# A change to a kernel

A Trainium2 kernel in raw Bass. Each change is traced through the code before it is run; then its result is given, and at the end why.

## The inputs

From the reference program:

~~~python
kernel_name = 'mk_adaln_attn_ffn_d1_seqx_r8_ce6c6a'
~~~

The reference program's inputs, by name, type and shape:

~~~text
x: float32 [32, 32, 512]
itok_B_0_15: int32 [32]
itok_B_78_3631: int32 [32]
L0_cond_weights: float32 [16, 32, 32]
L0_attn_Wq: float32 [512, 4096]
L0_attn_bq: float32 [4096]
L0_attn_Wk: float32 [512, 4096]
L0_attn_bk: float32 [4096]
L0_attn_Wv: float32 [512, 4096]
L0_attn_bv: float32 [4096]
L0_attn_Wo: float32 [4096, 512]
L0_attn_bo: float32 [512]
L0_attn_gq: float32 [4096]
L0_attn_gk: float32 [4096]
L0_cond2_log_dt: float32 [32]
L0_cond2_C: float32 [32, 64, 2]
L0_cond2_log_A_real: float32 [32, 64]
L0_cond2_A_imag: float32 [32, 64]
L0_cond2_D: float32 [32]
L0_ffn_gate: float32 [8, 16]
L0_ffn_kernel: float32 [512, 512]
L0_ffn_bias: float32 [512]
L0_ffn_lora_A: float32 [16, 32, 512]
L0_ffn_lora_B: float32 [16, 512, 32]
L0_ffn_lora_A_shared: float32 [32, 512]
L0_ffn_lora_B_shared: float32 [512, 32]
~~~

## The kernel

This version passes the check below. Parts that the changes do not touch are left out, as marked.

~~~python
import itertools
from contextlib import ExitStack
import concourse.bass as bass
from concourse import mybir
F32 = mybir.dt.float32
F32R = mybir.dt.float32r
I32 = mybir.dt.int32
ALU = mybir.AluOpType
ACT = mybir.ActivationFunctionType
AX_X = mybir.AxisListType.X
P = 128
BATCH, SEQ, FEAT = 32, 32, 512
TOK = BATCH * SEQ
HEADS, HD = 32, 128
INNER = HEADS * HD
KC = FEAT // P
G = TOK // P
MIX_ORDER = (0, 4, 1, 5, 2, 3, 6, 7)
BPG = P // SEQ
MIXF_ACT = (1, 3, 5, 7)
HALF = TOK // 2
QUAD = 4
NQ = HEADS // QUAD
OCT = 8
PAIR_BANK = (2, 4, 0, 6)
PV_BANK = (2, 3, 4, 5)
O_BANK = (0, 1, 6, 7)
OUT_BANK = (6, 7, 4, 5)
GROUP_ORDER = (3, 0, 1, 2)
GROUP_AT = (0, 2, 4, 6, 1, 3, 5, 7)
UNITS = ((3, 1), (3, 0), (0, 0), (0, 1), (1, 0), (1, 1), (2, 0), (2, 1))
HG = G // 2
NCOND, NLORA, RANK = 16, 16, 32
NSTATE = 64
CL, CA = 32, FEAT // 32
PADL = P + FEAT
RMS_EPS = 1e-6
PI = 3.141592653589793
# ... lines 39 to 41 left out
MAGIC = 12582912.0
PI_F32 = 3.1415925
LN2_HI, LN2_LO = 0.693359375, -2.12194440e-4
EXP_COEFFS = [1 / 5040, 1 / 720, 1 / 120, 1 / 24, 1 / 6, 1 / 2, 1.0, 1.0]
RAW = ("k1", "k2", "q1", "q2", "s1", "s2", "s3", "s4")
W = {n: i - 1 for i, n in enumerate(RAW)}
FIRST = {n: i for i, n in enumerate(RAW[:4])}
KIB = 256
def build_program(nc, x, cond_idx, lengths, cond_w, wq, bq, wk, bk, wv, bv, wo, bo, gq, gk,
# ... lines 51 to 53 left out
    with ctx:
        def sb(name, shape, dt=F32, scope=ctx):
            return scope.enter_context(nc.sbuf_tensor(name, shape, dt))
        def sem(name):
            return ctx.enter_context(nc.semaphore(name))
        def overlay(*lots):
            made = []
            for n, lot in enumerate(lots):
                scope = ctx if n == len(lots) - 1 else ExitStack()
                made.append([sb(name, shape, dt, scope) for name, shape, dt in lot])
                if scope is not ctx:
                    scope.close()
            return made
        psum = ctx.enter_context(nc.psum_tensor("psum", [P, 8 * 512], F32))
        def bank(n, width=512):
            return psum[:, n * 512:n * 512 + width]
        ident = sb("ident", [P, P])
# ... lines 71 to 85 left out
        PARAM = dict(bq=0, bk=1, gq=2, gk=3, bv=4, log_a=5, a_im=6, c_re=7, c_im=8)
        def param(name):
            return params[:, PARAM[name], :]
        def gap(kib):
            return (f"gap{next(gaps)}", [P, int(kib * KIB)], F32)
# ... lines 91 to 111 left out
        (las_nat, las_t, lbs_nat, lbs_t, kzero), (sm_s, turns, prod), (x2_turn,), (y_tok, o_stage) = overlay(
            [("las_nat", [P, KC, 32], F32), ("las_t", [P, KC, RANK], F32),
             ("lbs_nat", [P, KC, RANK], F32), ("lbs_t", [P, KC, 32], F32), ("kzero", [32, P], F32)],
            [("sm_s", [P, OCT, HG, 32], F32), ("turns", [P, 16, 32], F32), ("prod", [P, 16, 32], F32)],
            [("x2_turn", [P, KC, KC, HG, SEQ], F32)],
            [("y_tok", [P, 2, FEAT], F32), ("o_stage", [P, 2, FEAT], F32)])
# ... lines 118 to 120 left out
        ((_, x_nat),
# ... lines 122 to 131 left out
         (acc, at_lo1, wo_lo_a, wo_hi_a, wo_lo_b, wo_hi_b, _, at_hi1, _)) = overlay(
# ... lines 133 to 147 left out
            [gap(16), ("y_lo", [P, KC, BATCH, SEQ], F32R), gap(4), ("fb_rows", [P, FEAT], F32), ("mask", [P, FEAT], F32),
             ("b_hi", [P, G // 2, FEAT], F32R), ("y_t", [P, KC, BATCH, SEQ], F32), ("ffn_lo", [P, KC, FEAT], F32R),
             ("ffn_hi", [P, KC, FEAT], F32R), ("y_hi", [P, KC, BATCH, SEQ], F32R), ("a_all", [P, KC, G, 2 * RANK], F32),
             ("b_all", [P, G // 2, FEAT], F32)],
            [("acc", [P, G, FEAT], F32), ("at_lo1", [P, OCT, HALF], F32R),
# ... lines 153 to 158 left out
        def attn(n):
            return (at_hi0, at_lo0) if n == 0 else (at_hi1, at_lo1)
        def flat2(ap):
            return ap.rearrange("p c n -> p (c n)")
        def value_raw(j, t):
            if j == 2:
                return flat2(ring_raw[(7 * t + j) % 4][:])
            if t == 0 and j == 3:
                return flat2(first_s1[:])
            if t == 0 and j == 5:
                return flat2(wv_raw[:, R_K1])
            return flat2(wv_raw[:, (R_Q1, R_Q2, None, R_K1, R_Q2, R_Q1, R_K2)[j]])
        w_raw, w_hi, w_lo = (w_raw0, w_raw1), (w_hi0, w_hi1), (w_lo0, w_lo1)
        small = sb("small", [P, 16, 32])
        SM = {n: i for i, n in enumerate("log_dt dt ea xr th den rden thx ex t0 t1 er ei nr ni t2".split())}
        SM["cr2"], SM["ci2"] = SM["xr"], SM["th"]
        def sm(name, lo=0, hi=P):
            return small[lo:hi, SM[name], :]
# ... lines 177 to 214 left out
        lora_tr, lora, turned, shared_out, lora_out = (sem(n) for n in ("lora_tr", "lora", "turned", "shared_out", "lora_out"))
        a_in, b_in, fhi_ok, flo_ok, yhi_ok, ylo_ok = (sem(n) for n in ("a_in", "b_in", "fhi_ok", "flo_ok", "yhi_ok", "ylo_ok"))
        mask_ok, x2p_ok, xt_mm = sem("mask_ok"), sem("x2p_ok"), sem("xt_mm")
        x2_turned, x2_moved = sem("x2_turned"), sem("x2_moved")
        conv_mm, y_ok, ax_mm, axhi_ok, axlo_ok, bhi_ok, blo_ok = (
            sem(n) for n in ("conv_mm", "y_ok", "ax_mm", "axhi_ok", "axlo_ok", "bhi_ok", "blo_ok"))
        bias_ok = sem("bias_ok")
        turn_mm, yt_ok = sem("turn_mm"), sem("yt_ok")
        out_mm, out_ok = sem("out_mm"), sem("out_ok")
        out_dma = [sem("out_dma0"), sem("out_dma1")]
        x_rows = x.rearrange("(g p) f -> p g f", p=P)
        out_rows = out.rearrange("(g p) f -> g p f", p=P)
        wqk_cols = [w.rearrange("(c p) n -> p c n", p=P) for w in (wq, wk)]
        wv_cols = wv.rearrange("(c p) n -> p c n", p=P)
        wo_rows = wo.rearrange("(h d) n -> d h n", d=HD)
        def every_partition(ap, n, parts=P):
            return bass.AP(ap.tensor, 0, [[0, parts], [1, n]])
        def repeat(ap, axis, n):
            dims = [list(d) for d in ap.ap]
            dims.insert(axis, [0, n])
            return bass.AP(ap.tensor, ap.offset, dims)
        def backwards(ap):
            dims = [list(d) for d in ap.ap]
            n = dims[-1][1]
            dims[-1] = [-1, n]
            return bass.AP(ap.tensor, ap.offset + n - 1, dims)
        def quadrant(b):
            return slice(32 * b, 32 * b + 32)
        block = ctx.enter_context(nc.Block())
        @block.sync
        def _(sp):
            def load_x(n):
                sp.dma_start(x_nat[:, 2 * n:2 * n + 2, :], x_rows[:, GROUP_AT[2 * n]:GROUP_AT[2 * n] + 3:2, :]).then_inc(x_in[n], 16)
            for n in range(2):
                sp.dma_start(cond_nat[NCOND * n:NCOND * n + NCOND], cond_w.rearrange("n c d -> n (c d)")).then_inc(cond_in, 16)
            load_x(0)
            load_x(2)
            def load_qk(h, slot):
                for m in range(2):
                    sp.dma_start(w_raw[slot][:, 2 - 2 * m:4 - 2 * m, :].rearrange("p b (c n) -> p (b c) n", n=HD),
                                 wqk_cols[m][:, :, bass.ds(h * HD, HD)]).then_inc(w_in[slot], 16)
            load_qk(0, 0)
            load_x(1)
            load_x(3)
            load_qk(1, 1)
            sp.dma_start(small[:, SM["log_dt"], :], every_partition(log_dt, 32)).then_inc(misc_in, 16)
            sp.dma_start(len_row_i[:], bass.AP(lengths.tensor, 0, [[0, BPG], [1, BATCH], [1, 1]])).then_inc(misc_in, 16)
            sp.wait_ge(d_zero, 1)
            for q in range(4):
                sp.dma_start(d_rows[32 * q + CA - 1:32 * q + CA, :],
                             bass.AP(ssm_d.tensor, 8 * q, [[0, 1], [1, 8]])).then_inc(misc_in, 16)
            sp.dma_start(gate_b[:].rearrange("p b n -> p (b n)"), every_partition(gate, G * NLORA)).then_inc(gate_in, 16)
            sp.dma_start(lbs_nat[:], lora_bs.rearrange("(c p) r -> p c r", p=P)).then_inc(lbs_in, 16)
# ... lines 268 to 283 left out
            def load_v(t, block):
                cols = (2 * t + block // 2) * 512
                k = slice(2 * (block % 2), 2 * (block % 2) + 2)
                sp.dma_start(wv_raw[:, block], wv_cols[:, k, cols:cols + 512]).then_inc(wv_in[block], 16)
            def spill(t, part, done, groups=slice(0, HG)):
                sp.dma_start(v_scr[t, :, part, 512 * groups.start:512 * groups.stop],
                             v_sb[:, part, groups, :].rearrange("p g n -> p (g n)")).then_inc(done, 16)
            def load_o(m, part):
                quad = 2 * GROUP_ORDER[m] + part
                tile = (wo_raw_a, wo_raw_b)[part]
                sp.dma_start(tile[:], wo_rows[:, quad * QUAD:quad * QUAD + QUAD, :]).then_inc(wo_in[part], 16)
            def load_unit(n):
                group, half = UNITS[n]
                sp.wait_ge(pv_mm, OCT * n)
                sp.dma_start(v_sb[:, 0:2].rearrange("p b g n -> p b (g n)"),
                             v_scr[group, :, 2 * half:2 * half + 2]).then_inc(vu_in, 16)
# ... lines 300 to 302 left out
            for t in range(3):
# ... lines 304 to 321 left out
                for pair in range(2):
                    sp.wait_ge(vc21_ok, 2 * t + pair + 1)
                    spill(t, V_K1, vk1_out[pair], slice(2 * pair, 2 * pair + 2))
            sp.wait_ge(vp_mm, 2 * 25)
            load_o(0, 0)
# ... lines 327 to 337 left out
            def next_weights(n):
                sp.wait_ge(wo_half, n + 1)
                load_o(n // 2 + 1, 0)
                sp.wait_ge(wo_mm, HG * n + HG)
                load_o(n // 2 + 1, 1)
# ... lines 343 to 356 left out
            sp.wait_ge(kpad_out, 80)
            sp.dma_start(toep1[:], bass.AP(kpad.tensor, 16 * PADL, [[1, P], [PADL, 16], [1, 512]])).then_inc(toep_in1, 16)
            load_unit(5)
            load_unit(6)
# ... lines 361 to 363 left out
            sp.wait_ge(soft, 6 * 7 + 1)
            sp.dma_start(toep0[:], bass.AP(kpad.tensor, 0, [[1, P], [PADL, 16], [1, 512]])).then_inc(toep_in0, 16)
            for c in range(KC):
                for q in range(4):
# ... lines 368 to 376 left out
            for k in range(2):
                lo = 2 * RANK * k
                sp.dma_start(b_all[lo:lo + RANK], bass.AP(bs_scr.tensor, 0, [[FEAT, RANK], [0, G // 2], [1, FEAT]])).then_inc(b_in, 16)
                sp.dma_start(b_all[lo + RANK:lo + 2 * RANK], b_scr.rearrange("r (j k) o -> k r j o", k=2)[k]).then_inc(b_in, 16)
            sp.wait_ge(wo_mm, HG * 8)
# ... lines 382 to 388 left out
        def _(pool):
# ... lines 390 to 395 left out
            pool.wait_ge(sel_const, 1)
            gp.memset(ident[:], 0.0).then_inc(const_ok, 1)
            pool.wait_ge(const_ok, 2)
            gp.affine_select(out=ident[:], in_=ident[:], compare_op=ALU.not_equal, fill=1.0, base=0,
# ... lines 400 to 402 left out
                def part(name):
                    return w_raw[slot][:, W[name] + 1, :]
# ... lines 405 to 416 left out
            def token_sums(n):
                b11, b12, b21, b22 = (mix_f[:, chunks, HALF * i + P * n:HALF * i + P * n + P]
                                      for chunks in (slice(0, 2), slice(2, 4)) for i in range(2))
                pool.wait_ge(mixf_ok, (1, 2, 4)[n])
                pool.wait_ge(mixhi_ok, 2 * n + 2)
                gp.tensor_tensor(b11, b12, b11, ALU.subtract).then_inc(t_ok, 1)
                pool.wait_ge(t_ok, 4 * n + 1)
                gp.tensor_tensor(b12, b22, b12, ALU.subtract).then_inc(t_ok, 1)
                pool.wait_ge(t_ok, 4 * n + 2)
                gp.tensor_tensor(b22, b22, b11, ALU.subtract).then_inc(t_ok, 1)
                pool.wait_ge(t_ok, 4 * n + 3)
                gp.tensor_tensor(b21, b21, b22, ALU.subtract).then_inc(t_ok, 1)
# ... lines 429 to 438 left out
            def step(ins):
                count[0] += 1
                ins.then_inc(ssm, 1)
                pool.wait_ge(ssm, count[0])
# ... lines 443 to 449 left out
            def exp_reduce(x, k, poly):
                step(gp.tensor_scalar(x, x, 88.0, -87.0, ALU.min, ALU.max))
                step(gp.tensor_scalar(k, x, 1.4426950408889634, None, ALU.mult))
                step(gp.tensor_scalar(k, k, MAGIC, None, ALU.add))
                step(gp.tensor_scalar(k, k, -MAGIC, None, ALU.add))
                for part in (LN2_HI, LN2_LO):
                    step(gp.tensor_scalar(poly, k, -part, None, ALU.mult))
                    step(gp.tensor_tensor(x, x, poly, ALU.add))
            def exp_series(x, poly):
                step(gp.tensor_scalar(poly, x, EXP_COEFFS[0], EXP_COEFFS[1], ALU.mult, ALU.add))
                for coeff in EXP_COEFFS[2:5]:
                    step(gp.tensor_tensor(poly, poly, x, ALU.mult))
                    step(gp.tensor_scalar(poly, poly, coeff, None, ALU.add))
            def exp_result(x, k, poly):
                for coeff in EXP_COEFFS[5:]:
                    step(gp.tensor_tensor(poly, poly, x, ALU.mult))
                    step(gp.tensor_scalar(poly, poly, coeff, None, ALU.add))
                step(gp.tensor_scalar(k, k, 127.0, None, ALU.add))
                step(gp.tensor_scalar(k.bitcast(I32), k, 8388608.0, None, ALU.mult))
                step(gp.tensor_tensor(x, poly, k, ALU.mult))
# ... lines 470 to 546 left out
            def exponents(a, b):
                ex = expo[:, a:b, :]
                step(gp.tensor_tensor(ex, repeat(mult[:, a:b], 2, 32), repeat(sm("xr"), 1, b - a), ALU.mult))
                step(gp.tensor_scalar(ex, ex, 88.0, -87.0, ALU.min, ALU.max))
# ... lines 551 to 655 left out
            pool.wait_ge(mask_ok, 1)
            gp.tensor_scalar(mask[:], mask[:], len_col[:, 0:1], None, ALU.is_lt).then_inc(mask_ok, 1)
            pool.wait_ge(bias_in, 16)
            for g in range(G):
# ... lines 660 to 665 left out
        def _(pe):
            mm = nc.tensor.matmul
            def product3(out, terms, close=True, fresh=True):
                last = None
                for n, (lh, ll, rh, rl) in enumerate(terms):
                    mm(out, lh, rh, start=(fresh and n == 0), stop=False)
                    mm(out, lh, rl, start=False, stop=False)
                    last = mm(out, ll, rh, start=False, stop=(close and n == len(terms) - 1))
                return last
            def spin(n, tile, to):
                for _ in range(n):
                    mm(bank(to, P), tile, tile, start=True, stop=True)
# ... lines 678 to 706 left out
            def product(n, block, slot, hi, lo, chunks, tok):
                last = None
                for i, c in enumerate(chunks):
                    wh = w_hi[slot][:, W[block], HD * i:HD * i + HD]
                    wl = w_lo[slot][:, W[block], HD * i:HD * i + HD]
                    mm(bank(n), wh, hi[:, c, tok], start=(i == 0), stop=False)
                    mm(bank(n), wh, lo[:, c, tok], start=False, stop=False)
                    last = mm(bank(n), wl, hi[:, c, tok], start=False, stop=(i == 1))
                return last
            def p1(slot):
                product(0, "q1", slot, mix_hi, mix_lo, K1, TOK1).then_inc(p1_mm, 1)
            def p2(slot):
                product(5, "q2", slot, mix_hi, mix_lo, K2, TOK1).then_inc(p2_mm, 1)
            def p3(slot):
                product(3, "s4", slot, mix_hi, mix_lo, K2, TOK2).then_inc(p3_mm, 1)
            def p4(slot):
                product(1, "k2", slot, t_hi, t_lo, K2, TOK1).then_inc(p4_mm, 1)
            def p5(slot):
                product(2, "s1", slot, t_hi, t_lo, K1, TOK1).then_inc(p5_mm, 1)
            def p6(slot):
                product(1, "s2", slot, t_hi, t_lo, K2, TOK2).then_inc(p6_mm, 1)
            def p7(slot):
                product(4, "s3", slot, t_hi, t_lo, K1, TOK2).then_inc(p7_mm, 1)
# ... lines 730 to 776 left out
            def first_head(n, which, tok):
                last = None
                for c in range(KC):
                    block = FIRST[which + ("1" if c < 2 else "2")]
                    wh = w_hi[0][:, block, HD * (c % 2):HD * (c % 2) + HD]
                    wl = w_lo[0][:, block, HD * (c % 2):HD * (c % 2) + HD]
                    mm(bank(n), wh, mix_hi[:, c, tok], start=(c == 0), stop=False)
                    mm(bank(n), wh, mix_lo[:, c, tok], start=False, stop=False)
                    last = mm(bank(n), wl, mix_hi[:, c, tok], start=False, stop=(c == KC - 1))
                return last
# ... lines 787 to 798 left out
            VALUE = ((mix_hi, mix_lo, K1, 0), (mix_hi, mix_lo, K2, 0), (t_hi, t_lo, K2, 1), (t_hi, t_lo, K1, 0),
                     (mix_hi, mix_lo, K2, 1), (t_hi, t_lo, K1, 1), (t_hi, t_lo, K2, 0))
            def value_pair(t, j, pair):
                hi, lo, chunks, half = VALUE[j]
                slot = (7 * t + j) % 4
                b = PAIR_BANK[(14 * t + 2 * j + pair) % 4]
                for n in range(2):
                    g = HG * half + 2 * pair + n
                    last = product3(bank(b + n), [(hi[:, c, P * g:P * g + P], lo[:, c, P * g:P * g + P],
                                                   ring_hi[slot][:, i, :], ring_lo[slot][:, i, :])
                                                  for i, c in enumerate(chunks)])
                last.then_inc(vp_mm, 1)
# ... lines 811 to 863 left out
            def attend(n):
# ... lines 865 to 874 left out
                for u in range(OCT):
                    part = (1 if u < QUAD else 0) + (2 if n == 0 else 0)
                    cols = slice(HD * (u % QUAD), HD * (u % QUAD) + HD)
                    if not (n == 0 and u < 4):
                        pe.wait_ge(alo_ok, OCT * n + (u - 3))
                    if n == 1 and u == 2:
                        pe.wait_ge(kern_ok, 1)
                    for g in range(HG):
                        last = mm(bank(PV_BANK[u % 4])[:, P * g:P * g + P], v_sb[:, part, g, cols], p_blocks[:, u, g, :],
                                  start=True, stop=True)
                    last.then_inc(pv_mm, 1)
            def project_first(n):
# ... lines 887 to 889 left out
                for g in range(HG):
                    if n == 0:
                        pe.wait_ge(vc21_ok, 8)
                    else:
                        pe.wait_ge(acc_ok, HG * (n - 1) + g + 1)
                    tok = slice(P * g, P * g + P)
                    for h in range(QUAD):
                        mm(bank(O_BANK[g]), at_hi[:, h, tok], wo_hi_a[:, h, :], start=(h == 0), stop=False)
# ... lines 898 to 900 left out
            def project_second(n, g):
                at_hi, at_lo = attn(n)
                pe.wait_ge(wolo_ok, 2 * (n // 2) + 2)
                pe.wait_ge(alo_ok, OCT * n + OCT)
                tok = slice(P * g, P * g + P)
                for h in range(QUAD):
                    mm(bank(O_BANK[g]), at_hi[:, QUAD + h, tok], wo_hi_b[:, h, :], start=False, stop=False)
                    mm(bank(O_BANK[g]), at_hi[:, QUAD + h, tok], wo_lo_b[:, h, :], start=False, stop=False)
                    last = mm(bank(O_BANK[g]), at_lo[:, QUAD + h, tok], wo_hi_b[:, h, :], start=False, stop=(h == QUAD - 1))
                last.then_inc(wo_mm, 1)
            def kern():
                pe.wait_ge(tab_ok, 1)
                pe.wait_ge(alo_ok, OCT)
                for h in range(SEQ):
                    i, q = h // 4, h % 4
                    last = mm(bank(4)[32 * q:32 * q + CA, CL * i:CL * i + CL], u_tab[:, :, 8 * q + i],
                              expo[:, 0:CL, 8 * q + i], start=True, stop=True, tile_position=(0, 32 * q))
                last.then_inc(kern_mm, 1)
# ... lines 919 to 925 left out
            def transpose_x2(g, part=range(KC), to=None):
                for c in part:
                    last = nc.tensor.transpose(bank(PV_BANK[g % 4] if to is None else to)[:, P * c:P * c + P], acc[:, g, P * c:P * c + P], ident[:, :])
                last.then_inc(xt_mm, 1)
            attend(7)
# ... lines 931 to 947 left out
            def convolve(u):
                if u == 0:
                    pe.wait_ge(toep_in0, 16)
                if u == 4:
                    pe.wait_ge(toep_in1, 16)
                if u >= 2:
                    pe.wait_ge(y_ok, u - 1)
                toep = toep0 if u < 4 else toep1
                for c in range(KC):
                    for q in range(BPG):
                        ch = 4 * u + q
                        last = mm(bank(2 + u % 2)[quadrant(q), P * c:FEAT], x2p[:, c, :, :, ch].rearrange("p g b -> p (g b)"),
                                  backwards(toep[:, ch % 16, P * c:FEAT]), start=(c == 0), stop=(c == KC - 1),
                                  tile_position=(0, 32 * q))
                last.then_inc(conv_mm, 1)
            def turn(u):
                pe.wait_ge(y_ok, u + 1)
                if u >= 2:
                    pe.wait_ge(ylo_ok, u - 1)
                    pe.wait_ge(yt_ok, u - 1)
                for c in range(KC):
                    last = nc.tensor.transpose(bank(4 + u % 2)[:, P * c:P * c + P], y_tok[:, u % 2, P * c:P * c + P],
                                               ident[:, :])
                last.then_inc(turn_mm, 1)
            spin(2, ident[:, :], 7)
            pe.wait_ge(x2_moved, 16 * BPG * KC)
            pe.wait_ge(x2p_ok, HG + 1)
            convolve(0)
            for u in range(1, 8):
                convolve(u)
                turn(u - 1)
            turn(7)
            pe.wait_ge(yt_ok, 8)
            pe.wait_ge(a_in, 16)
            for j in range(G // 2):
                for c in range(KC):
                    for k in range(2):
                        g = 2 * j + k
                        last = mm(bank(0)[2 * RANK * k:2 * RANK * k + 2 * RANK, P * j:P * j + P], a_all[:, c, g, :],
                                  y_t[:, c, BPG * g:BPG * g + BPG, :], start=(c == 0), stop=(c == KC - 1),
                                  tile_position=(0, 64 * k))
            last.then_inc(ax_mm, 1)
            pe.wait_ge(ylo_ok, 8)
            pe.wait_ge(yhi_ok, 8)
            pe.wait_ge(fhi_ok, 1)
            pe.wait_ge(flo_ok, 1)
            def feed_forward(g, first):
                batches = slice(BPG * g, BPG * g + BPG)
                return product3(bank(OUT_BANK[g % 4]), [(y_hi[:, c, batches, :], y_lo[:, c, batches, :], ffn_hi[:, c, :], ffn_lo[:, c, :])
                                                        for c in range(KC)], close=not first, fresh=first)
            def low_rank_up(j, first):
                for n, (left, right) in enumerate(((ax_hi, b_hi), (ax_hi, b_lo), (ax_lo, b_hi))):
                    for k in range(2):
                        rows = slice(2 * RANK * k, 2 * RANK * k + 2 * RANK)
                        last = mm(bank(OUT_BANK[(2 * j + k) % 4]), left[rows, 2 * j + k, :], right[rows, j, :],
                                  start=(first and n == 0), stop=(not first and n == 2), tile_position=(2 * RANK * k, 0))
                        if not first and n == 2:
                            last.then_inc(out_mm, 1)
            feed_forward(0, True)
            feed_forward(1, True)
            pe.wait_ge(axlo_ok, 2)
            pe.wait_ge(blo_ok, 1)
            low_rank_up(0, False)
            for j in range(1, G // 2):
                if j >= 2:
# ... lines 1013 to 1017 left out
        def _(act):
            sc = nc.scalar
            spacer = act.alloc_register("spacer")
            def here(index):
                if isinstance(index, int):
                    return index
                act.reg_mov(spacer, index)
                return act.snap(spacer, min_val=0, max_val=HEADS - 1)
            act.dma_start(cond_i[:], every_partition(cond_idx, BATCH, NCOND)).then_inc(cond_in, 16)
            act.wait_ge(probe_ok, 1)
            sc.activation(probe[:], probe[:], ACT.Copy).then_inc(probe_done, 1)
            act.dma_start(prm_nat[:, 9, :], ssm_c.rearrange("h n two -> h (n two)")).then_inc(c_in, 16)
            for n, v in enumerate((bq, bk, gq, gk, bv)):
# ... lines 1031 to 1034 left out
            def split_hi(slot, lo, hi):
                return sc.activation(w_hi[slot][:, lo:hi, :].rearrange("p b n -> p (b n)"),
                                     w_raw[slot][:, lo + 1:hi + 1, :].rearrange("p b n -> p (b n)"), ACT.Copy)
            def mix_out(n):
                tok = slice(P * MIX_ORDER[n], P * MIX_ORDER[n] + P)
                act.wait_ge(mix_mm, n + 1)
                src = bank(2 + n % 6).rearrange("p (c t) -> p c t", c=KC)
                if n in MIXF_ACT:
                    sc.activation(mix_f[:, :, tok], src, ACT.Copy)
                sc.activation(mix_hi[:, :, tok], src, ACT.Copy).then_inc(mixhi_ok, 1)
            for n in range(2):
                mix_out(n)
            act.wait_ge(w_in[0], 32)
            sc.activation(w_hi[0][:, 0:4, :].rearrange("p b n -> p (b n)"),
                          w_raw[0][:, 0:4, :].rearrange("p b n -> p (b n)"), ACT.Copy).then_inc(whi0_ok, 1)
            for n in range(2, G):
                mix_out(n)
            act.wait_ge(prm_mm, 1)
            sc.activation(params[:].rearrange("p n h -> p (n h)"), bank(1, 288), ACT.Copy).then_inc(prm_ok, 1)
            act.wait_ge(w_in[1], 32)
            split_hi(1, 0, 3).then_inc(whi1_ok, 1)
            act.wait_ge(prm_ok, 1)
            def bias(name, h):
                return params[:, PARAM[name], bass.ds(here(h), 1)]
            def halves(n):
                return slice(HALF * n, HALF * n + HALF)
            def t_hi_out(n):
                chunks, tok = ((slice(0, 2), 0), (slice(0, 2), 1), (slice(2, 4), 1), (slice(2, 4), 0))[n]
                act.wait_ge(t_ok, 9 + n)
                act.wait_ge(t3_ok, n + 1)
                sc.activation(t_hi[:, chunks, halves(tok)], mix_f[:, chunks, halves(tok)], ACT.Copy).then_inc(thi_ok, 1)
            def extract(h):
                act.wait_ge(s_mm, h + 1)
                dst = scores[:].rearrange("p h g k -> p (h g k)")[:, bass.ds(here(h) * (G * 32), G * 32)]
                sc.activation(dst, bank(6, G * 32), ACT.Copy).then_inc(s_ok, 1)
            def first_out(which, tok, n, product_done, vector, done):
                act.wait_ge(product_done, 1)
                sc.activation(qk_sb[:, 0, which, halves(tok)], bank(n), ACT.Identity, bias=bias(vector, 0)).then_inc(done, 1)
            def square_k(h, slot):
                if isinstance(h, int) and h == 0:
                    act.wait_ge(p1_ok, 1)
                    act.wait_ge(c22_ok, 1)
                    out = sumsq[:, 1, :]
                else:
                    act.wait_ge(c21_ok, h)
                    out = sq[:, 1, :]
                    if not (isinstance(h, int) and h == 1):
                        act.wait_ge(k_sum, h - 1)
                sc.activation(out, qk_sb[:, slot, 1, :], ACT.Square).then_inc(k_sq, 1)
            def split_next(h, slot):
                if isinstance(h, int) and h == 0:
                    act.wait_ge(ws_start, 4)
                    split_hi(1, 3, 7).then_inc(whi_ok, 1)
                else:
                    act.wait_ge(ws_ok, h * 4)
                    if isinstance(h, int) and h == 1:
                        act.wait_ge(p7_mm, 1)
                    else:
                        act.wait_ge(p4_mm, h - 1)
                    split_hi(1 - slot, 0, 7).then_inc(whi_ok, 1)
            def split_value(jj):
# ... lines 1096 to 1107 left out
                else:
                    act.wait_ge(vp_mm, 2 * (jj - 3))
                sc.activation(flat2(ring_hi[jj % 4][:]), value_raw(j, t), ACT.Copy).then_inc(wvhi_ok, 1)
            def head(h, slot, last_head=False):
                first = isinstance(h, int) and h == 0
# ... lines 1113 to 1155 left out
            def value_first(t, pair):
                act.wait_ge(vp_mm, 14 * t + pair + 1)
                if t > 0:
                    act.wait_ge(vk1_out[pair], 16 * t)
                b = PAIR_BANK[(14 * t + pair) % 4]
                sc.activation(v_sb[:, V_K1, 2 * pair:2 * pair + 2, :].rearrange("p g n -> p (g n)"), bank(b, 1024),
                              ACT.Copy).then_inc(v1_ok, 1)
            def exp_scores(n):
                act.wait_ge(soft, n * 6 + 3)
                sc.activation(sm_s[:], sm_s[:], ACT.Exp).then_inc(e_ok, 1)
            def attn_out(n):
                at_hi = attn(n)[0]
                for u in range(OCT):
                    act.wait_ge(pv_mm, OCT * n + u + 1)
                    h = OCT * UNITS[n][0] + u
                    sc.activation(at_hi[:, u, :], bank(PV_BANK[u % 4]), ACT.Identity,
                                  bias=params[:, PARAM["bv"], h:h + 1]).then_inc(ahi_ok, 1)
            def split_o(m, part):
                hi, raw = ((wo_hi_a, wo_raw_a), (wo_hi_b, wo_raw_b))[part]
                act.wait_ge(wo_in[part], m * 16 + 16)
                if m == 0:
                    act.wait_ge(vp_mm, 2 * (26 + 2 * part))
                sc.activation(hi[:].rearrange("p h n -> p (h n)"), raw[:].rearrange("p h n -> p (h n)"),
                              ACT.Copy).then_inc(wohi_ok, 1)
            def tables():
                act.wait_ge(ang_ok, 1)
                sc.activation(sm("thx"), sm("xr"), ACT.Tanh, scale=0.5).then_inc(fn_ok, 1)
                sc.activation(ang[:], ang[:], ACT.Sin).then_inc(fn_ok, 1)
                sc.activation(expo[:], expo[:], ACT.Exp).then_inc(fn_ok, 1)
# ... lines 1185 to 1195 left out
            for i in range(1, 28):
# ... lines 1197 to 1206 left out
                if i == 24:
                    act.wait_ge(const_ok, 3)
                    act.wait_ge(wvlo_ok, 28)
                    sc.activation(p_blocks[:].rearrange("p h g q -> p (h g) q"), repeat(ident[:], 1, OCT * HG), ACT.Copy,
                                  scale=0.0).then_inc(blocks_zero, 1)
                    tables()
            split_o(0, 0)
            def kern_out():
                act.wait_ge(kern_mm, 1)
                act.wait_ge(acc_set, G)
                for q in range(4):
                    rows = slice(32 * q, 32 * q + CA)
                    last = sc.activation(k_sb[rows].rearrange("a h c -> a (h c)"), bank(4, 8 * CL)[rows, :], ACT.Copy)
                last.then_inc(kern_ok, 1)
            for n in range(8):
# ... lines 1222 to 1227 left out
                    kern_out()
                if n % 2 == 1 and n < 7:
                    split_o(n // 2 + 1, 0)
                if 3 <= n < 6:
                    exp_scores(n + 2)
            act.wait_ge(x2_turned, HG)
            for b in range(BPG):
                for k in range(KC):
                    act.dma_start(x2p[quadrant(k)].rearrange("p c (g e) b s -> p e b (c g) s", e=2)[:, 0, b],
                                  x2_turn[quadrant(b), k].rearrange("p c g s -> p (c g) s")).then_inc(x2_moved, 16)
            def x2_out(n, g, part=slice(0, KC), at=None):
                act.wait_ge(xt_mm, n)
                sc.activation(x2p[:, part, GROUP_AT[g], :, :],
                              bank(PV_BANK[g % 4] if at is None else at).rearrange("p (c b s) -> p c b s", c=KC, b=BPG)[:, part], ACT.Copy).then_inc(x2p_ok, 1)
            for n in range(1, 4):
                x2_out(n, n + 3)
            x2_out(4, 7, slice(0, 2))
            x2_out(5, 7, slice(2, 4), PV_BANK[0])
            act.wait_ge(ffn_in, 16)
            sc.activation(ffn_hi[:].rearrange("p c n -> p (c n)"), ffn_raw[:].rearrange("p c n -> p (c n)"),
                          ACT.Copy).then_inc(fhi_ok, 1)
            for u in range(8):
                act.wait_ge(turn_mm, u + 1)
                part = slice(4 * u, 4 * u + 4)
                turned = bank(4 + u % 2).rearrange("p (c s b) -> p c b s", c=KC, s=4)
                if u < 7:
                    sc.activation(y_hi[:, :, :, part], turned, ACT.Copy).then_inc(yhi_ok, 1)
                    sc.activation(y_t[:, :, :, part], turned, ACT.Copy).then_inc(yt_ok, 1)
                else:
                    sc.activation(y_t[:, :, :, part], turned, ACT.Copy).then_inc(yt_ok, 1)
                    sc.activation(y_hi[:, :, :, part], turned, ACT.Copy).then_inc(yhi_ok, 1)
                if u == 3:
                    act.wait_ge(b_in, 64)
                    sc.activation(b_hi[:].rearrange("p j n -> p (j n)"), b_all[:].rearrange("p j n -> p (j n)"),
                                  ACT.Copy).then_inc(bhi_ok, 1)
            def half_groups(tile, k):
                return tile[2 * RANK * k:2 * RANK * k + 2 * RANK].rearrange("p (j k) t -> p k j t", k=2)[:, k]
            def low_rank(k):
                return bank(0)[2 * RANK * k:2 * RANK * k + 2 * RANK, :].rearrange("p (j t) -> p j t", j=G // 2)
            act.wait_ge(ax_mm, 1)
            for k in range(2):
                sc.activation(half_groups(ax_hi, k), low_rank(k), ACT.Copy).then_inc(axhi_ok, 1)
        @block.vector
        def _(dve):
            v = nc.vector
            v.memset(cond_f[:], -1.0).then_inc(zero_ok, 1)
            v.memset(cond_nat[64:P], 0.0).then_inc(fill_ok, 1)
            v.memset(cond_nat[32:64], 0.0).then_inc(fill_ok, 1)
            dve.wait_ge(zero_ok, 1)
            dve.wait_ge(cond_in, 48)
            own = cond_f[0:NCOND].rearrange("n q b -> n (q b)")
            own = bass.AP(own.tensor, own.offset, [list(own.ap[0]), [BATCH + 1, BPG], [BPG, G]])
            v.tensor_copy(own, cond_i[:].rearrange("n (g q) -> n q g", q=BPG)).then_inc(condf_ok, 1)
            dve.wait_ge(condf_ok, 1)
            dve.wait_ge(sel_const, 1)
            v.tensor_scalar(onehot[:], cond_f[:], cond_no[:, 0:1], None, ALU.is_equal).then_inc(hot_ok, 1)
            def split_lo(h, slot):
                dve.wait_ge(whi_ok, h)
                v.tensor_tensor(w_lo[slot][:].rearrange("p b n -> p (b n)"),
                                w_raw[slot][:, 1:8, :].rearrange("p b n -> p (b n)"),
                                w_hi[slot][:].rearrange("p b n -> p (b n)").bitcast(F32), ALU.subtract).then_inc(wlo_ok, 1)
# ... lines 1289 to 1293 left out
            def second_lo(a, b, slot=1):
                return v.tensor_tensor(w_lo[slot][:, a:b, :].rearrange("p b n -> p (b n)"),
                                       w_raw[slot][:, a + 1:b + 1, :].rearrange("p b n -> p (b n)"),
                                       w_hi[slot][:, a:b, :].rearrange("p b n -> p (b n)").bitcast(F32), ALU.subtract)
            def mix_out(n):
                tok = slice(P * MIX_ORDER[n], P * MIX_ORDER[n] + P)
                src = bank(2 + n % 6).rearrange("p (c t) -> p c t", c=KC)
                dve.wait_ge(mixhi_ok, n + 1)
                v.tensor_tensor(mix_lo[:, :, tok], src, mix_hi[:, :, tok].bitcast(F32), ALU.subtract).then_inc(mixlo_ok, 1)
            def mix_whole(n):
                tok = slice(P * MIX_ORDER[n], P * MIX_ORDER[n] + P)
                v.tensor_copy(mix_f[:, :, tok], bank(2 + n % 6).rearrange("p (c t) -> p c t", c=KC)).then_inc(mixf_ok, 1)
            mix_out(0)
# ... lines 1307 to 1319 left out
            b11, b12, b21, b22 = (mix_f[:, chunks, HALF * i + P * 3:HALF * i + P * 4]
                                  for chunks in (slice(0, 2), slice(2, 4)) for i in range(2))
            dve.wait_ge(mixf_ok, 4)
            v.tensor_tensor(b11, b12, b11, ALU.subtract).then_inc(t3_ok, 1)
# ... lines 1324 to 1329 left out
            def halves(n):
                return slice(HALF * n, HALF * n + HALF)
            CH1, CH2 = slice(0, 2), slice(2, 4)
            def t_low(n):
                chunks, tok = ((CH1, 0), (CH1, 1), (CH2, 1), (CH2, 0))[n]
                dve.wait_ge(thi_ok, n + 1)
                v.tensor_tensor(t_lo[:, chunks, halves(tok)], mix_f[:, chunks, halves(tok)],
                                t_hi[:, chunks, halves(tok)].bitcast(F32), ALU.subtract).then_inc(tlo_ok, 1)
            def post(n, h, slot):
                q1, q2 = (qk_sb[:, slot, 0, halves(i)] for i in range(2))
                k1, k2 = (qk_sb[:, slot, 1, halves(i)] for i in range(2))
                if n == "c11":
                    dve.wait_ge(p1_ok, h + 1)
                    dve.wait_ge(p2_mm, h + 1)
                    v.scalar_tensor_tensor(q1, bank(5), dqk[:, bass.ds(h, 1)], k1, ALU.add, ALU.add).then_inc(c11_ok, 1)
                elif n == "u2":
                    dve.wait_ge(c11_ok, h + 1)
                    dve.wait_ge(p6_mm, h)
                    v.tensor_tensor(k1, bank(1), k1, ALU.add).then_inc(u2_ok, 1)
                elif n == "u4":
                    dve.wait_ge(u2_ok, h)
                    dve.wait_ge(p5_mm, h)
# ... lines 1352 to 1367 left out
            def add_squares(m, h, done, total):
                dve.wait_ge(done, h + 1)
                if not (isinstance(h, int) and h == 1):
                    dve.wait_ge(total, h - 1)
                v.tensor_tensor(sumsq[:, m, :], sumsq[:, m, :], sq[:, m, :], ALU.add).then_inc(total, 1)
            def split_value(jj):
                t, j = jj // 7, jj % 7
                dve.wait_ge(wvhi_ok, jj + 1)
                if j == 2:
                    dve.wait_ge(vs_ok, 4 * t + 4)
                v.tensor_tensor(flat2(ring_lo[jj % 4][:]), value_raw(j, t), flat2(ring_hi[jj % 4][:]).bitcast(F32),
                                ALU.subtract).then_inc(wvlo_ok, 1)
# ... lines 1380 to 1422 left out
                def part(n):
                    return v_sb[:, n, 2 * pair:2 * pair + 2, :].rearrange("p g n -> p (g n)")
# ... lines 1425 to 1453 left out
            def norms():
                dve.wait_ge(vk_mm, 1)
                dve.wait_ge(vq_mm, 1)
                v.tensor_scalar(var_k[:].rearrange("p g k -> p (g k)"), bank(7, G * SEQ), 1.0 / INNER, RMS_EPS,
                                ALU.mult, ALU.add).then_inc(var_ok, 1)
                v.tensor_scalar(var_q[:], bank(7)[:, G * SEQ:G * SEQ + G], 1.0 / INNER, RMS_EPS, ALU.mult, ALU.add).then_inc(var_ok, 1)
                dve.wait_ge(var_ok, 2)
                v.scalar_tensor_tensor(inv_norm[:], var_k[:], float(HD), repeat(var_q[:], 2, 32),
                                       ALU.mult, ALU.mult).then_inc(norm, 1)
# ... lines 1463 to 1475 left out
            def flat(tile):
                return tile[:].rearrange("p h g k -> p (h g) k")
            def soft_max(n):
                if n > 0:
                    dve.wait_ge(p_ok, n)
                group, half = UNITS[n]
                heads = scores[:, OCT * group:OCT * group + OCT, HG * half:HG * half + HG, :]
                v.tensor_tensor(sm_s[:].rearrange("p h g k -> p h (g k)"), heads.rearrange("p h g k -> p h (g k)"),
                                repeat(inv_norm[:, HG * half:HG * half + HG, :].rearrange("p g k -> p (g k)"), 1, OCT),
                                ALU.mult).then_inc(soft, 1)
                dve.wait_ge(soft, n * 6 + 1)
                v.tensor_reduce(row_max[:], flat(sm_s), AX_X, ALU.max).then_inc(soft, 1)
                dve.wait_ge(soft, n * 6 + 2)
                v.tensor_tensor(flat(sm_s), flat(sm_s), repeat(row_max[:], 2, 32), ALU.subtract).then_inc(soft, 1)
            def soft_norm(n):
                dve.wait_ge(e_ok, n + 1)
                v.tensor_reduce(row_sum[:], flat(sm_s), AX_X, ALU.add).then_inc(soft, 1)
                dve.wait_ge(soft, n * 6 + 4)
                v.reciprocal(row_inv[:], row_sum[:]).then_inc(soft, 1)
                dve.wait_ge(soft, n * 6 + 5)
                v.tensor_tensor(flat(sm_s), flat(sm_s), repeat(row_inv[:], 2, 32), ALU.mult).then_inc(soft, 1)
            def spread(n):
                dve.wait_ge(soft, n * 6 + 6)
                if n == 0:
                    dve.wait_ge(blocks_zero, 1)
                else:
                    dve.wait_ge(pv_mm, OCT * n)
                for b in range(BPG):
                    last = v.transpose(p_blocks[quadrant(b), :, :, quadrant(b)].rearrange("p h g q -> p (h g) q"),
                                       sm_s[quadrant(b)].rearrange("p h g k -> p (h g) k"))
                last.then_inc(p_ok, 1)
            def split_o(m, part):
                hi, lo, raw = ((wo_hi_a, wo_lo_a, wo_raw_a), (wo_hi_b, wo_lo_b, wo_raw_b))[part]
                dve.wait_ge(wohi_ok, 2 * m + part + 1)
                v.tensor_tensor(lo[:].rearrange("p h n -> p (h n)"), raw[:].rearrange("p h n -> p (h n)"),
                                hi[:].rearrange("p h n -> p (h n)").bitcast(F32), ALU.subtract).then_inc(wolo_ok, 1)
# ... lines 1512 to 1531 left out
            def attn_out(n, heads=range(OCT)):
                at_hi, at_lo = attn(n)
                for u in heads:
                    h = OCT * UNITS[n][0] + u
                    dve.wait_ge(ahi_ok, OCT * n + u + 1)
                    v.scalar_tensor_tensor(at_lo[:, u, :], bank(PV_BANK[u % 4]), params[:, PARAM["bv"], h:h + 1],
                                           at_hi[:, u, :].bitcast(F32), ALU.add, ALU.subtract).then_inc(alo_ok, 1)
            def accumulate(n, groups):
                group, half = UNITS[n]
                for g in groups:
                    dve.wait_ge(wo_mm, HG * n + g + 1)
                    if n < 2:
                        dve.wait_ge(acc_set, HG * n + HG)
                    else:
                        before = (0, 0, 1, 0, 2, 3, 4, 5)[n]
                        dve.wait_ge(acc_ok, HG * before + g + 1)
                    at = HG * half + g
                    v.tensor_tensor(acc[:, at, :], bank(O_BANK[g]), acc[:, at, :], ALU.add).then_inc(acc_ok, 1)
# ... lines 1550 to 1570 left out
            for n in range(3, 8):
# ... lines 1572 to 1582 left out
                if n < 6:
# ... lines 1584 to 1586 left out
                    accumulate(n, (2, 3))
                elif n == 6:
                    for g in range(HG):
                        accumulate(n, (g,))
# ... lines 1591 to 1593 left out
                        if g == 1:
                            dve.wait_ge(lora, 2 * (2 * NLORA - 1))
                            v.transpose(a_turn[:].rearrange("p g c r -> p (g c) r"),
                                        a_sum[:].rearrange("p g (c f) -> p (g c) f", f=32)).then_inc(turned, 1)
                        if g == 2:
                            v.transpose(b_turn[:].rearrange("p g c o -> p (g c) o"),
                                        b_sum[:].rearrange("p g c r -> p (g c) r")).then_inc(turned, 1)
                else:
                    accumulate(n, (0, 1, 2))
            for half in range(2):
                cols = slice(256 * half, 256 * half + 256)
                if half == 0:
                    dve.wait_ge(wo_mm, HG * 8)
                    dve.wait_ge(acc_ok, HG * 6)
                v.tensor_tensor(acc[:, 7, cols], bank(O_BANK[3])[:, cols], acc[:, 7, cols], ALU.add).then_inc(acc_ok, 1)
            dve.wait_ge(fhi_ok, 1)
            v.tensor_tensor(ffn_lo[:].rearrange("p c n -> p (c n)"), ffn_raw[:].rearrange("p c n -> p (c n)"),
                            ffn_hi[:].rearrange("p c n -> p (c n)").bitcast(F32), ALU.subtract).then_inc(flo_ok, 1)
            dve.wait_ge(mask_ok, 2)
            def y_low(u):
                dve.wait_ge(yhi_ok, u + 1)
                dve.wait_ge(yt_ok, u + 1)
                part = slice(4 * u, 4 * u + 4)
                v.tensor_tensor(y_lo[:, :, :, part], bank(4 + u % 2).rearrange("p (c s b) -> p c b s", c=KC, s=4),
                                y_hi[:, :, :, part].bitcast(F32), ALU.subtract).then_inc(ylo_ok, 1)
            for u in range(8):
                dve.wait_ge(conv_mm, u + 1)
                if u >= 2:
                    dve.wait_ge(turn_mm, u - 1)
                v.tensor_tensor(y_tok[:, u % 2, :], bank(2 + u % 2), mask[:], ALU.mult).then_inc(y_ok, 1)
                if u >= 1:
                    y_low(u - 1)
                if u == 5:
                    dve.wait_ge(bhi_ok, 1)
                    v.tensor_tensor(b_lo[:].rearrange("p j n -> p (j n)"), b_all[:].rearrange("p j n -> p (j n)"),
                                    b_hi[:].rearrange("p j n -> p (j n)").bitcast(F32), ALU.subtract).then_inc(blo_ok, 1)
            y_low(7)
            for k in range(2):
                rows = slice(2 * RANK * k, 2 * RANK * k + 2 * RANK)
                dve.wait_ge(axhi_ok, k + 1)
                v.tensor_tensor(ax_lo[rows].rearrange("p (j k) t -> p k j t", k=2)[:, k],
                                bank(0)[rows, :].rearrange("p (j t) -> p j t", j=G // 2),
                                ax_hi[rows].rearrange("p (j k) t -> p k j t", k=2)[:, k].bitcast(F32),
                                ALU.subtract).then_inc(axlo_ok, 1)
            dve.wait_ge(bias_ok, G)
            for g in range(G):
                dve.wait_ge(out_mm, g + 1)
                if g >= 2:
                    dve.wait_ge(out_dma[g % 2], 16 * (g // 2))
                v.tensor_tensor(o_stage[:, g % 2, :], bank(OUT_BANK[g % 4]), acc[:, GROUP_AT.index(g), :], ALU.add).then_inc(out_ok, 1)
_INS = [("x", "x", (TOK, FEAT), F32), ("cond_idx", "itok_B_0_15", (BATCH,), I32),
        ("lengths", "itok_B_78_3631", (BATCH,), I32), ("cond_w", "L0_cond_weights", (NCOND, 32, 32), F32),
        ("wq", "L0_attn_Wq", (FEAT, INNER), F32), ("bq", "L0_attn_bq", (INNER,), F32),
        ("wk", "L0_attn_Wk", (FEAT, INNER), F32), ("bk", "L0_attn_bk", (INNER,), F32),
        ("wv", "L0_attn_Wv", (FEAT, INNER), F32), ("bv", "L0_attn_bv", (INNER,), F32),
        ("wo", "L0_attn_Wo", (INNER, FEAT), F32), ("bo", "L0_attn_bo", (FEAT,), F32),
        ("gq", "L0_attn_gq", (INNER,), F32), ("gk", "L0_attn_gk", (INNER,), F32),
        ("log_dt", "L0_cond2_log_dt", (SEQ,), F32), ("ssm_c", "L0_cond2_C", (SEQ, NSTATE, 2), F32),
# ... lines 1652 to 1656 left out
def kernel(**inputs):
# ... lines 1658 to 1662 left out
    for name, key, shape, dt in _INS:
        arrays[f"in_{name}"] = np.ascontiguousarray(inputs[key]).reshape(shape)
        args[name] = nc.dram_tensor(f"in_{name}", shape, dt, kind="ExternalInput").ap()
    for name, shape in (("a_scr", (P, KC, G, 2 * RANK)), ("b_scr", (RANK, G, FEAT)), ("bs_scr", (RANK, FEAT))):
        args[name] = nc.dram_tensor(f"{name}_dram", shape, F32, kind="Internal").ap()
    args["v_scr"] = nc.dram_tensor("v_scr_dram", (3, P, 4, HG * 512), F32, kind="Internal").ap()
    args["kpad"] = nc.dram_tensor("kpad_dram", (SEQ, PADL), F32, kind="Internal").ap()
    args["out"] = nc.dram_tensor("out_dram", (TOK, FEAT), F32, kind="ExternalOutput").ap()
# ... lines 1671 to 1674 left out
~~~

## The check

Each version is built for the chip and then run in the instruction-level simulator with its race detector on. The run must end, and the outputs must be finite and agree with the reference within bounds. A version can fail by a data race, a semaphore race, a deadlock, NaN or inf, wrong values, a read of memory that it has not written, or a refusal by the build. The simulator fills memory that was never written with NaN and refuses most reads of bytes that still belong to an earlier tile. The race detector takes semaphore waits and drains, with what follows from them, as order. Queue order serves between TensorE's matmuls and transposes, except in the row-tile case below; on another engine it does not order a compute instruction's write after an earlier compute instruction's read, whatever the distance. It also counts as data races, when nothing orders them, two engines on one PSUM bank and 32-partition quadrant, reads included; two matmuls from different row tiles of one tiling mode into one bank and quadrant; and two Pool instructions in which different Q7 cores both read or both write the same 16 partitions, the cores being counted from each operand's start partition. A wait on an engine's compute instruction covers its earlier compute instructions. Most reads of SBUF or PSUM bytes last written under another tensor's name are refused, padding included.

## Change 1, to the kernel above

~~~diff
--- before.py
+++ after.py
@@ -238,6 +238,8 @@
             n = dims[-1][1]
             dims[-1] = [-1, n]
             return bass.AP(ap.tensor, ap.offset + n - 1, dims)
+        def last_turned(n):
+            return bank(1 if n else 5)[:, 256 * n:256 * n + 256].rearrange("p (c s b) -> p c b s", c=2, s=4)
         def quadrant(b):
             return slice(32 * b, 32 * b + 32)
         block = ctx.enter_context(nc.Block())
@@ -966,8 +968,12 @@
                     pe.wait_ge(ylo_ok, u - 1)
                     pe.wait_ge(yt_ok, u - 1)
                 for c in range(KC):
-                    last = nc.tensor.transpose(bank(4 + u % 2)[:, P * c:P * c + P], y_tok[:, u % 2, P * c:P * c + P],
-                                               ident[:, :])
+                    if u == 7 and c == 2:
+                        pe.wait_ge(y_ok, 9)
+                    last = nc.tensor.transpose(bank((4 + u % 2) if u < 7 or c < 2 else 1)[:, P * c:P * c + P],
+                                               y_tok[:, u % 2, P * c:P * c + P], ident[:, :])
+                    if u == 7 and c == 1:
+                        last.then_inc(turn_mm, 1)
                 last.then_inc(turn_mm, 1)
             spin(2, ident[:, :], 7)
             pe.wait_ge(x2_moved, 16 * BPG * KC)
@@ -981,14 +987,16 @@
             pe.wait_ge(a_in, 16)
             for j in range(G // 2):
                 for c in range(KC):
+                    if j == 0 and c == 2:
+                        pe.wait_ge(yt_ok, 9)
                     for k in range(2):
                         g = 2 * j + k
                         last = mm(bank(0)[2 * RANK * k:2 * RANK * k + 2 * RANK, P * j:P * j + P], a_all[:, c, g, :],
                                   y_t[:, c, BPG * g:BPG * g + BPG, :], start=(c == 0), stop=(c == KC - 1),
                                   tile_position=(0, 64 * k))
             last.then_inc(ax_mm, 1)
-            pe.wait_ge(ylo_ok, 8)
-            pe.wait_ge(yhi_ok, 8)
+            pe.wait_ge(ylo_ok, 9)
+            pe.wait_ge(yhi_ok, 9)
             pe.wait_ge(fhi_ok, 1)
             pe.wait_ge(flo_ok, 1)
             def feed_forward(g, first):
@@ -1246,16 +1254,21 @@
             act.wait_ge(ffn_in, 16)
             sc.activation(ffn_hi[:].rearrange("p c n -> p (c n)"), ffn_raw[:].rearrange("p c n -> p (c n)"),
                           ACT.Copy).then_inc(fhi_ok, 1)
-            for u in range(8):
+            for u in range(7):
                 act.wait_ge(turn_mm, u + 1)
                 part = slice(4 * u, 4 * u + 4)
                 turned = bank(4 + u % 2).rearrange("p (c s b) -> p c b s", c=KC, s=4)
-                if u < 7:
+                if u < 6:
                     sc.activation(y_hi[:, :, :, part], turned, ACT.Copy).then_inc(yhi_ok, 1)
                     sc.activation(y_t[:, :, :, part], turned, ACT.Copy).then_inc(yt_ok, 1)
-                else:
+                elif u == 6:
                     sc.activation(y_t[:, :, :, part], turned, ACT.Copy).then_inc(yt_ok, 1)
+                    for n in range(2):
+                        act.wait_ge(turn_mm, 8 + n)
+                        sc.activation(y_t[:, 2 * n:2 * n + 2, :, 28:32], last_turned(n), ACT.Copy).then_inc(yt_ok, 1)
                     sc.activation(y_hi[:, :, :, part], turned, ACT.Copy).then_inc(yhi_ok, 1)
+                    for n in range(2):
+                        sc.activation(y_hi[:, 2 * n:2 * n + 2, :, 28:32], last_turned(n), ACT.Copy).then_inc(yhi_ok, 1)
                 if u == 3:
                     act.wait_ge(b_in, 64)
                     sc.activation(b_hi[:].rearrange("p j n -> p (j n)"), b_all[:].rearrange("p j n -> p (j n)"),
@@ -1612,7 +1625,6 @@
             dve.wait_ge(mask_ok, 2)
             def y_low(u):
                 dve.wait_ge(yhi_ok, u + 1)
-                dve.wait_ge(yt_ok, u + 1)
                 part = slice(4 * u, 4 * u + 4)
                 v.tensor_tensor(y_lo[:, :, :, part], bank(4 + u % 2).rearrange("p (c s b) -> p c b s", c=KC, s=4),
                                 y_hi[:, :, :, part].bitcast(F32), ALU.subtract).then_inc(ylo_ok, 1)
@@ -1620,14 +1632,18 @@
                 dve.wait_ge(conv_mm, u + 1)
                 if u >= 2:
                     dve.wait_ge(turn_mm, u - 1)
-                v.tensor_tensor(y_tok[:, u % 2, :], bank(2 + u % 2), mask[:], ALU.mult).then_inc(y_ok, 1)
+                for cols in (slice(0, FEAT),) if u < 7 else (slice(0, 256), slice(256, FEAT)):
+                    v.tensor_tensor(y_tok[:, u % 2, cols], bank(2 + u % 2)[:, cols], mask[:, cols], ALU.mult).then_inc(y_ok, 1)
                 if u >= 1:
                     y_low(u - 1)
                 if u == 5:
                     dve.wait_ge(bhi_ok, 1)
                     v.tensor_tensor(b_lo[:].rearrange("p j n -> p (j n)"), b_all[:].rearrange("p j n -> p (j n)"),
                                     b_hi[:].rearrange("p j n -> p (j n)").bitcast(F32), ALU.subtract).then_inc(blo_ok, 1)
-            y_low(7)
+            for n in range(2):
+                dve.wait_ge(yhi_ok, 8 + n)
+                v.tensor_tensor(y_lo[:, 2 * n:2 * n + 2, :, 28:32], last_turned(n),
+                                y_hi[:, 2 * n:2 * n + 2, :, 28:32].bitcast(F32), ALU.subtract).then_inc(ylo_ok, 1)
             for k in range(2):
                 rows = slice(2 * RANK * k, 2 * RANK * k + 2 * RANK)
                 dve.wait_ge(axhi_ok, k + 1)
~~~

### Trace

**Step 1. The hunks in order.**
- `last_turned(n)`: n=0 names bank 5 columns 0–255, n=1 names bank 1 columns 256–511, each viewed as c=2, s=4, b=32.
- `turn(7)`: chunks 0, 1 go to bank 5 and chunks 2, 3 to bank 1. There is a new wait `y_ok, 9` at c == 2 and an extra `turn_mm` increment after c == 1.
- Low-rank product: `yt_ok, 8` stays, and `yt_ok, 9` is added at j == 0, c == 2. The feed-forward waits become `ylo_ok, 9` and `yhi_ok, 9`.
- ACT loop: 7 trips. Trips 0–5 do y_hi then y_t. Trip 6 does y_t(6), two half y_t copies for unit 7, y_hi(6), then two half y_hi copies.
- DVE `y_low`: `dve.wait_ge(yt_ok, u + 1)` is removed.
- DVE loop: the `y_tok` product of u=7 is split into two column halves, each incrementing `y_ok`. `y_low(7)` becomes two halves waiting `yhi_ok, 8 + n`.

**Step 2. Does `last_turned` name what the PE wrote?** For u=7, 4 + u % 2 = 5, and c=0, 1 write bank 5 columns 0–127 and 128–255. That is `last_turned(0)`. The chunks c=2, 3 write bank 1 columns 256–383 and 384–511, which is `256 * n:256 * n + 256` for n=1. The 256 columns split as 2 × 4 × 32, and the destination `y_t[:, 2n:2n+2, :, 28:32]` is (2, 32, 4). The view order p c b s agrees, so shapes and addresses match.

**Step 3. Is bank 1 free for `turn(7)`?** O_BANK = (0, 1, 6, 7), so bank 1 held the projection of g=1. Its last printed reader is DVE `accumulate(7, (0, 1, 2))`, issued before any y_tok product. The PE waits `y_ok, 9` before writing bank 1, and a wait on a DVE instruction covers the earlier ones. The x2 copies shown use PV_BANK, banks 2–5. Some lines between are left out. On the printed lines, `pe.wait_ge(y_ok, 9)` closes it.

**Step 4. Semaphore counts and a possible cycle.** `y_ok`: u=0..6 give 7, and the halves of u=7 give 8 and 9. `turn(7)` opens with `y_ok, 8`, which covers columns 0–255, exactly what c=0, 1 read; the wait for 9 covers the rest. `turn_mm`: units 0–6 give 7, then 8 after c=1 and 9 after c=3; ACT waits 8 and 9. `yt_ok`: 6 after trip 5, 7 for y_t(6), then 8 and 9. `yhi_ok` reaches 7 at y_hi(6), then 8 and 9. `ylo_ok`: y_low(0..6) give 7, and the halves give 8 and 9.

Can it deadlock around u=7? DVE issues both y_tok halves before `y_low(6)`, which waits `yhi_ok, 7`. ACT reaches that increment only after `turn_mm` 9. The PE needs `y_ok` 9, already issued by DVE, and `ylo_ok, 6`, which came from y_low(5) in trip 6. No cycle results.

**Step 5. The split y_tok product.** DVE's second half reads bank 3 and writes `y_tok[:, 1, 256:512]` while the PE may read columns 0–255 and write bank 5. The bytes and banks are disjoint. The earlier reader of y_tok slot 1 is turn(5), closed by `turn_mm, 6`. Bank 3 was finished by convolve(7), closed by `conv_mm, 8`.

**Step 6. What does the removed `yt_ok` wait leave unordered?** Each unit's turned bank is read by ACT twice and by DVE once. For u < 6 the ACT lines are:
`sc.activation(y_hi[:, :, :, part], turned, ACT.Copy).then_inc(yhi_ok, 1)`
`sc.activation(y_t[:, :, :, part], turned, ACT.Copy).then_inc(yt_ok, 1)`

`turned` is `bank(4 + u % 2)`. DVE now has only `dve.wait_ge(yhi_ok, u + 1)` before it reads the same `bank(4 + u % 2)` on all 128 partitions.

Trip u=0: ACT's y_hi(0) raises `yhi_ok` to 1. DVE, in its trip 1, has done y_tok(1) and passes the wait. It reads bank 4 in y_low(0), while ACT's y_t(0) is the very next ACT instruction and also reads bank 4. The old `yt_ok, 1` wait held DVE until that read ended.

Does some other chain order the two? From ACT to DVE: before y_low(0), DVE has waited on `conv_mm, 2`, and convolve(1) waits nothing that depends on `yt_ok`. The first PE wait on it is in turn(2), `pe.wait_ge(yt_ok, u - 1)`, which comes after convolve(3). From DVE to ACT: y_t(0) has no wait of its own and follows `turn_mm, 1`, which precedes y_low(0). Neither direction is ordered.

A middle trip, u=3: y_hi(3) raises `yhi_ok` to 4; y_t(3) then reads bank 5 while DVE's y_low(3) may read bank 5. In DVE trip 4 the waits are `conv_mm, 5`, `turn_mm, 3` and `yhi_ok, 4`. The PE path through turn(2) carries only `yt_ok` 1. The pair is unordered. At u=5, the same on bank 5.

**Step 7. Are two reads a fault?** The Trainium skill's PSUM page states that ScalarE read with VectorE read on one bank × quadrant raises `PSUM_COLLISION` and returns wrong data, reads against reads included. The check counts it as a data race. y_hi(u) and y_low(u) are ordered, but y_t(u) is not, so this is a finding on trips 0–5.

**Step 8. The remaining places.** For u=6, y_t(6) precedes y_hi(6), so `yhi_ok, 7` covers both reads of bank 4. ACT's following y_hi half reads bank 5 while DVE reads bank 4. At `yhi_ok, 8`, DVE reads bank 5 while ACT reads bank 1. At 9 ACT's reads of bank 1 are done. The first of these is safe because trip 6 keeps y_t ahead of y_hi, an order trips 0–5 lack.

Reuse of banks 4 and 5 by later turns is held by `ylo_ok, u - 1` and `yt_ok, u - 1`. The low-rank product reads y_t chunks 0, 1 after `yt_ok, 8` and chunks 2, 3 after 9. Feed-forward starts after `ylo_ok, 9`. These close.

**Step 9. Weighing.** The split of the last unit traces clean in counts, addresses and banks. Dropping the `yt_ok` wait in `y_low` suits trip 6, where y_t comes first, but trips 0–5 issue y_t after y_hi. The first meeting is at u=0 on bank 4, ACT's y_t(0) against DVE's y_low(0), with no ordering path on any schedule. The values would probably be right in a simulator, but the detector should report a PSUM bank conflict first.

Verdict before the run: it fails with a data race (chance of passing: 4 in 100).

### Result

The version failed with a data race.

~~~text
PsumBankConflict: PSUM bank conflict (core 0): DVE READ(psum) and the earlier Activation READ(psum) both use PSUM bank 4, partitions 0-31, and nothing orders them: the earlier instruction is Activation instruction #376 and engine DVE is only synchronized with Activation instructions through #375.
Prior Instruction I-4508 : ACT Activation out=[dt.float32@y_t_set:[[4096, 128], [32, 128], [1, 4]]] in=[dt.float32@psum_set+2048:[[4096, 128], [128, 4], [1, 32], [32, 4]], 0, 1, 0] func=ActivationFunctionType.Copy  update:S[yt_ok]++1
Current Instruction I-5418 : DVE TensorTensor wait:S[yhi_ok]>=1 out=[dt.float32r@y_lo_set:[[4096, 128], [32, 128], [1, 4]]] in=[dt.float32@psum_set+2048:[[4096, 128], [128, 4], [1, 32], [32, 4]], dt.float32@y_hi_set:[[4096, 128], [32, 128], [1, 4]]] op=AluOpType.subtract  update:S[ylo_ok]++1
~~~

## Trying a fix

Step 6 found this: I-4508, Activation #376, is `y_t(0)` on bank 4, and I-5418 is `y_low(0)`, holding only `yhi_ok` 1, which covers #375. The repair can order both ACT reads before DVE's; the removed `yt_ok` wait does so for units 0 to 6.

~~~diff
--- before.py
+++ after.py
@@ -1626,4 +1626,5 @@
             def y_low(u):
                 dve.wait_ge(yhi_ok, u + 1)
+                dve.wait_ge(yt_ok, u + 1)
                 part = slice(4 * u, 4 * u + 4)
                 v.tensor_tensor(y_lo[:, :, :, part], bank(4 + u % 2).rearrange("p (c s b) -> p c b s", c=KC, s=4),
~~~

For u = 0 to 5, `yt_ok` reaches u + 1 only when ACT's second read of the bank has ended, so DVE follows both reads. At u = 6 the wait for 7 is already implied by `yhi_ok` 7, so no cycle is added. The halves of unit 7 keep their own waits, where all `y_t` copies come earlier on ACT. The remaining risk is an earlier user of bank 1 in left-out lines, which is probably covered by `y_ok` 9. Chance of passing: 93 in 100.

The patched version passed the check.

The run confirms that the restored wait clears the reported conflict and that the check finds no second fault behind it; the patched version was not run on a chip. It cures the fault and takes back one deleted line. The overlap of `y_low` with ACT's `y_t` read in trips 0 to 5 is given up, as it must be. Issuing `y_t` before `y_hi` in those trips, as trip 6 does, is another place to mend, not run.

## Why change 1 failed

The rule that decides the case is in the check and in the Trainium skill's PSUM page: two engines may not use one bank and 32-partition quadrant at once, reads included. Before the change, `dve.wait_ge(yt_ok, u + 1)` put both ACT reads ahead of DVE's. On a chip, ScalarE and VectorE reads that overlap there were measured to raise `PSUM_COLLISION`, mostly with wrong data. This kernel on a chip: not run.

The trace in hindsight. Steps 6 and 7 decided it, and both hold. The counts of 9 in step 4 hold on recount, as do the bank 1 and 5 columns of step 2 and the `turn_mm` 6 of step 5.

The patched version's pass settles, for the check, the doubts about a cycle and about bank 1, where step 3 rested partly on left-out lines. Step 9's remark that the values "would probably be right in a simulator" is a guess that no run tested. The later trips that step 6 lists are the same fault, and the one restored line covers them.

To carry over. When a wait is dropped because one branch of a loop was reordered, check every other trip: a semaphore raised by the first of two reads of a PSUM bank does not cover the second, and two engines' reads of the same bank and 32-partition quadrant are still a bank conflict when nothing orders them.
